# A change to a kernel

A Trainium2 kernel in raw Bass. Each change is traced through the code before it is run; then its result is given, and at the end why.

## The inputs

The reference program's inputs, by name, type and shape:

~~~text
L0_attn_x: float32 [1, 2048, 128]
L0_attn_time_decay: float32 [128, 1]
L0_attn_time_first: float32 [128, 1]
L0_attn_time_mix: float32 [1, 1, 128]
L0_attn_Wk: float32 [128, 128]
L0_attn_Wv: float32 [128, 128]
L0_attn_Wr: float32 [128, 128]
L0_attn_Wo: float32 [128, 128]
L0_ffn_Wg: float32 [128, 8]
L0_ffn_bg: float32 [8]
L0_ffn_W1: float32 [8, 128, 512]
L0_ffn_b1: float32 [8, 512]
L0_ffn_W2: float32 [8, 512, 128]
L0_ffn_b2: float32 [8, 128]
L0_ffn_Ws1: float32 [1, 128, 512]
L0_ffn_bs1: float32 [1, 512]
L0_ffn_Ws2: float32 [1, 512, 128]
L0_ffn_bs2: float32 [1, 128]
L0_c: float32 [1, 128]
L0_wmod: float32 [128, 768]
L1_attn_Wq: float32 [128, 128]
L1_attn_bq: float32 [128]
L1_attn_Wk: float32 [128, 128]
L1_attn_bk: float32 [128]
L1_attn_Wv: float32 [128, 128]
L1_attn_bv: float32 [128]
L1_ffn_router_w: float32 [8, 128]
L1_ffn_wg: float32 [8, 128, 512]
L1_ffn_wu: float32 [8, 128, 512]
L1_ffn_wd: float32 [8, 512, 128]
L1_c: float32 [1, 128]
L1_wmod: float32 [128, 768]
~~~

## The kernel

This version passes the check below. Parts that the changes do not touch are left out, as marked.

~~~python
from contextlib import ExitStack, contextmanager
import concourse.bass as bass
from concourse import mybir
F32 = mybir.dt.float32
BF16 = mybir.dt.bfloat16
I32 = mybir.dt.int32
ALU = mybir.AluOpType
ACT = mybir.ActivationFunctionType
AX = mybir.AxisListType
D = 128
NT = 2048
TB = 512
NB = NT // TB
NTILE = NT // 128
E = 8
F = 512
FC = F // 128
H = 16
DK = D // H
# ... lines 20 to 33 left out
XW = 256
XT = 2 * NT // XW + E - 1
XB = 4
XG = 6
NCHUNK = 2 * XT
WX = F + FC * D + FC + D
TD, TF, TM, C0, C1, BQ, BK = range(7)
SA, CA, GA, SB, CB, GB = range(6)
class Shared:
    pass
def blk(b, n=TB):
    return slice(b * n, (b + 1) * n)
def rows_stats(dve, S, k, b):
    n = NB * k + b + 1
    for u in range(4):
        last = dve.bn_stats(S.stats[:, 4 * b + u, :], S.x_tok[:, 4 * b + u, :])
    last.then_inc(S.ln_stats, 1)
    dve.wait_ge(S.ln_stats, n)
    for u in range(4):
        last = dve.bn_aggr(S.moments[:, 4 * b + u, :], S.stats[:, 4 * b + u, :])
    last.then_inc(S.ln_moments, 1)
# ... lines 55 to 61 left out
def rows_normal(eng, S, k, b):
    eng.wait_ge(S.ln_root, NB * k + b + 1)
    for u in range(4):
        t = 4 * b + u
        last = eng.tensor_scalar(S.hn[:, t, :], S.x_tok[:, t, :], S.moments[:, t, 0:1], S.inv_sd[:, t:t + 1], ALU.subtract, ALU.mult)
    last.then_inc(S.hn_ready, 1)
def rows_turn(pe, S, k, b, bank):
    n = NB * k + b + 1
    pe.wait_ge(S.hn_ready, n)
    if n > 2:
        pe.wait_ge(S.h_ready, n - 2)
    for u in range(4):
        last = pe.transpose(bank[:, blk(u, 128)], S.hn[:, 4 * b + u, :], S.ident)
    last.then_inc(S.hn_turned, 1)
# ... lines 76 to 80 left out
    def link(ins):
        S.linked += 1
        ins.then_inc(S.link_sem, 1)
        eng.wait_ge(S.link_sem, S.linked)
    return link
def router_block(pe, S, logits_ps, router_w, k, b, done):
    pe.wait_ge(S.h_ready, NB * k + b + 1)
    for u in range(4):
        t = 4 * b + u
        last = pe.matmul(logits_ps[:, blk(t, E)], h_tile(S, k, t), router_w, start=True, stop=True)
    last.then_inc(done, 1)
def stage_mix(nc, S, A):
    with ExitStack() as ctx:
        sb = lambda n, s, d=F32: ctx.enter_context(nc.sbuf_tensor(n, s, d))
        ps = lambda n: ctx.enter_context(nc.psum_tensor(n, [128, TB], F32))
# ... lines 96 to 98 left out
        w_out = sb("w_out", [128, D])
        small = sb("small", [128, 16])
# ... lines 101 to 115 stand in the diff
        logits_ps, mod_ps = ps("logits0"), ps("mod_ps")
        decay, first, one_m_tm = small[:, 0:1], small[:, 1:2], small[:, 2:3]
        silu_c, c_exp = small[:, 4:6], small[:, 6:8]
        mods = S.mod[:, :].rearrange("p (l m) -> p l m", l=2)
        sem = S.sem
        w_in, wmix_in, c_exped, silu_done, mod_mm = sem("w_in"), sem("wmix_in"), sem("c_exped"), sem("silu_done"), sem("mod_mm")
# ... lines 122 to 128 stand in the diff
        def _(pool):
            pool.wait_ge(S.one_set, 1)
            for b in range(NB):
                rows_root(pool, S, 0, b)
            def bound_k(b):
                pool.wait_ge(k_copied, b + 1)
# ... lines 135 to 159 stand in the diff
            sp.dma_start(S.cols[:, :], A["cols"]).then_inc(S.cols_in, 16)
            sp.dma_start(S.x_tok[:, blk(0, 4), :], A["x_rows"][:, blk(0, 4), :]).then_inc(S.x_in[0], 16)
            sp.dma_start(wmod[:, 0, 0:2 * D], A["wmod"][:, 0, 0:2 * D]).then_inc(w_in, 16)
            sp.dma_start(S.consts[:, 0:128], A["consts"][:, 0:128]).then_inc(S.ident_in, 16)
            for b in range(1, NB):
                sp.dma_start(S.x_tok[:, blk(b, 4), :], A["x_rows"][:, blk(b, 4), :]).then_inc(S.x_in[b], 16)
# ... lines 166 to 168 left out
            sp.dma_start(S.wr0[:, :], A["wg0"]).then_inc(S.rest_in, 16)
# ... lines 170 to 175 stand in the diff
                             S.hn[:, blk(b, 4), :]).then_inc(S.h_stored, 16)
        @block.tensor
        def _(pe):
# ... lines 179 to 181 left out
            pe.wait_ge(w_in, 16)
# ... lines 183 to 188 left out
            def kvr(b):
                pe.wait_ge(S.h_ready, b + 1)
                for j, bank in enumerate((k_ps, v_ps, r_ps)):
                    if b:
                        pe.wait_ge((k_copied, kv_done, r_read)[j], b)
# ... lines 194 to 204 stand in the diff
            pe.wait_ge(S.rest_in, 64)
# ... lines 206 to 212 left out
            for n, j in enumerate((GA, GB, 6 + GB)):
                last = pe.matmul(mod_ps[:, 128 + 128 * n:256 + 128 * n], S.mod[:, j:j + 1].to_broadcast([128, 128]), S.ident,
                                 start=True, stop=True)
# ... lines 216 to 229 stand in the diff
            act.activation(c_exp, S.cols[:, C0:C1 + 1], ACT.Exp, scale=-1.0).then_inc(c_exped, 1)
            act.activation(first, S.cols[:, TF:TF + 1], ACT.Exp).then_inc(coef, 1)
            act.activation(decay, S.cols[:, TD:TD + 1], ACT.Exp).then_inc(coef, 1)
            act.wait_ge(coef, 2)
            act.activation(decay, decay, ACT.Exp, scale=-1.0).then_inc(coef, 1)
            act.wait_ge(S.one_set, 1)
# ... lines 236 to 266 stand in the diff
            dve.memset(sum_kv[:, 0:1], 0.0)
            dve.memset(sum_k[:, 0:1], 0.0)
            link(dve.memset(decay_row[:, :], 0.0))
# ... lines 270 to 274 left out
            dve.wait_ge(coef, 3)
            link(dve.tensor_scalar(decay_row[:, :], decay_row[:, :], decay, None, ALU.add))
            def stats(b):
# ... lines 278 to 308 left out
            def out_weights():
# ... lines 310 to 355 stand in the diff
                                   S.bgB[:, :].unsqueeze(1).to_broadcast([128, NTILE, E]), ALU.add))
def top2_vector(dve, S, link, R, layer):
    wide = lambda a: a.unsqueeze(2).to_broadcast([128, NTILE, E])
    rev = S.rev.unsqueeze(1).to_broadcast([128, NTILE, E])
# ... lines 360 to 365 left out
    def pick(src, top, hot):
# ... lines 367 to 375 left out
class Routing:
    def __init__(self, sb, k):
# ... lines 378 to 383 left out
        self.top1 = sb(f"rt{k}_top1", [128, NTILE])
        self.top2 = sb(f"rt{k}_top2", [128, NTILE])
def stage_gelu_moe(nc, S, A):
    with ExitStack() as ctx:
# ... lines 388 to 395 stand in the diff
        hit = sb("hit0", [128, 128])
# ... lines 397 to 408 left out
        chunk_f = sb("chunk_f0", [128, 2, NTILE])
        in_chunk = sb("in_chunk0", [128, 2, NTILE, NCHUNK])
        tagged = sb("tagged0", [128, 2, NTILE, 2, NCHUNK])
        row_f = sb("row_f0", [128, 2, NCHUNK])
        gates = sb("gates0", [128, NCHUNK])
        from_row = sb("from_row0", [128, NCHUNK], I32)
# ... lines 415 to 421 stand in the diff
        hid_sb = sb("hid_sb", [128, FC, TB])
        hid = [S.sd[:, blk(f)] for f in range(FC)] + [hid_sb[:, f, :] for f in range(FC)]
        in_part = S.y_tok
# ... lines 425 to 428 left out
        turn_ps, slot_ps = aside[:, 128:256], aside[:, 256:384]
        offset_ps, total_ps, start_ps, passed_ps = aside[:, 384:385], aside[:, 385:386], aside[:, 386:387], aside[:, 388:388 + XT + XB]
        map_ps = aside[:, 416:416 + 2 * NCHUNK]
        part_iota, chunk_iota = maps[:, 0:128], maps[:, 128:128 + NCHUNK]
# ... lines 433 to 469 stand in the diff
            def turn_sel():
                pe.wait_ge(sorted_0, 1)
                pe.transpose(turn_ps, R.gate[:, :, :].rearrange("p e c -> p (e c)"), S.ident).then_inc(turned_0, 1)
# ... lines 473 to 482 left out
            def turn_slots():
                pe.wait_ge(sorted_0, 2)
                pe.wait_ge(w_row_ready, 1)
                pe.transpose(slot_ps, rank[:, :], S.ident).then_inc(turned_0, 1)
# ... lines 487 to 492 stand in the diff
                if n == 3:
                    last.then_inc(mapped, 1)
            def hidden_shared(b, f):
# ... lines 496 to 498 left out
                pe.matmul(hid_ps[n % 4][:, :], ws[:, blk(f, 128)], h_block(S, 1, b), start=True, stop=True).then_inc(hid_ready, 1)
# ... lines 500 to 580 left out
        def _(act):
# ... lines 582 to 584 left out
            for n in range(NB * FC):
# ... lines 586 to 588 left out
                act.activation(hid[n % (2 * FC)], hid_ps[n % 4][:, :], ACT.Gelu,
                               bias=ws[:, F + FC * D + n % FC:F + FC * D + n % FC + 1]).then_inc(gelu_done, 1)
            act.wait_ge(shared_used, NB * 4)
            for t in range(XT):
# ... lines 593 to 595 left out
                for f in range(FC):
                    act.wait_ge(hid_ready, FC * (NB + t) + f + 1)
                    act.activation(hid[FC * p + f][:, 0:XW], hid_ps[f][:, 0:XW], ACT.Gelu,
                                   bias=w[:, F + FC * D + f:F + FC * D + f + 1]).then_inc(gelu_done, 1)
        @block.vector
        def _(dve):
# ... lines 602 to 636 left out
            link(dve.tensor_copy(chunk_f[:, :, :], slot_chunk[:, :, :]))
            def add_shared(b):
                dve.wait_ge(shared_used, 4 * (b + 1))
# ... lines 640 to 650 stand in the diff
                                      part_iota.unsqueeze(1).to_broadcast([128, 8, 128]), ALU.is_equal).then_inc(tags_ready, 1)
            add_shared(0)
            dve.wait_ge(mapped, 1)
            row_ps, gate_ps = map_ps[:, 0:NCHUNK], map_ps[:, NCHUNK:2 * NCHUNK]
# ... lines 655 to 669 left out
            def scale(t):
# ... lines 671 to 689 left out
        def _(pool):
# ... lines 691 to 699 left out
            def scatter(t):
                pool.wait_ge(y_scaled, t + 1)
# ... lines 702 to 707 stand in the diff
                gather(t)
            for t in range(XT):
                if t + XG - 1 < XT:
                    gather(t + XG - 1)
                scatter(t)
Q_PARTS = (0, 0, 0, 1, 1, 2)
K_PARTS = (0, 1, 2, 0, 1, 0)
KP = DK * len(Q_PARTS)
KM = KP + 3
VW = DK + 1
HEAD_B = 64
def stage_qkv(nc, S, A):
# ... lines 720 to 747 stand in the diff
                    sp.dma_start(A["qk_parts"][j].rearrange("s d h t -> (d h) s t")[:, :, blk(b)],
# ... lines 749 to 755 stand in the diff
                    n = 2 * b + j
                    if n >= 2:
                        pe.wait_ge(rest_done, n - 1)
                    pe.matmul(qk_ps[j][:, :], wqkv[:, j, :], h_block(S, 2, b), start=True, stop=True).then_inc(qk_mm, 1)
# ... lines 760 to 764 left out
            def place(b):
                for j in range(2):
                    pe.wait_ge(part3, 2 * b + j + 1)
                    for p in range(2):
                        n = 4 * b + 2 * j + p
                        if n >= 2:
                            pe.wait_ge(placed, n - 1)
                        for s in range(3):
                            last = pe.matmul(pick_ps[n % 2][0:HEAD_B + KP, :], pick[:, j, p, s, :], parts[:, b % 2, j, s, :],
                                             start=(s == 0), stop=(s == 2))
                        last.then_inc(picked, 1)
            def turn(b):
                rows_turn(pe, S, 2, b, turn_ps[b % 2])
            turn(0)
            turn(1)
# ... lines 780 to 786 stand in the diff
            place(1)
            project(3)
            place(2)
# ... lines 790 to 795 stand in the diff
                act.activation(h_block(S, 2, b), turn_ps[b % 2][:, :], ACT.Identity, bias=S.mod[:, 6 + SA:7 + SA],
                               scale=S.mod[:, 6 + CA:7 + CA]).then_inc(S.h_ready, 1)
            def place(b):
                for j, op in enumerate((S.qop, S.kop)):
                    for p in range(2):
                        n = 4 * b + 2 * j + p
                        act.wait_ge(picked, n + 1)
                        rows = slice(0, HEAD_B + KP)
                        if j == 0:
                            act.activation(op[rows, p, blk(b)], pick_ps[n % 2][rows, :], ACT.Copy).then_inc(placed, 1)
                        else:
                            act.activation(op[rows, p, blk(b)], pick_ps[n % 2][rows, :], ACT.Identity,
                                           bias=one_col[rows, :]).then_inc(placed, 1)
            def first_parts(b):
                for j in range(2):
# ... lines 811 to 815 left out
                    act.activation(parts[:, b % 2, j, 0, :], qk_ps[j][:, :], ACT.Identity,
                                   bias=S.cols[:, BQ + j:BQ + j + 1]).then_inc(part1, 1)
# ... lines 818 to 830 left out
            for b in range(2, NB):
                first_parts(b)
                second_parts(b)
                place(b - 1)
            place(NB - 1)
        @block.vector
# ... lines 837 to 843 stand in the diff
                link(dve.tensor_tensor(x, x, S.y_tok[0][:, blk(b, 4), :], ALU.add))
                dve.tensor_tensor(x, x, S.y_tok[1][:, blk(b, 4), :], ALU.add).then_inc(S.x_ready, 1)
                dve.wait_ge(S.x_ready, NB + b + 1)
                rows_stats(dve, S, 2, b)
            def split(b):
                for j in range(2):
                    n = 2 * b + j
                    dve.wait_ge(part1, n + 1)
                    dve.scalar_tensor_tensor(rest[:, b % 2, j, :], qk_ps[j][:, :], S.cols[:, BQ + j:BQ + j + 1], parts[:, b % 2, j, 0, :],
                                             ALU.add, ALU.subtract).then_inc(rest_done, 1)
# ... lines 854 to 858 left out
                for j in range(2):
                    n = 2 * b + j
                    dve.wait_ge(part2, n + 1)
                    dve.tensor_tensor(parts[:, b % 2, j, 2, :], rest[:, b % 2, j, :], parts[:, b % 2, j, 1, :],
                                      ALU.subtract).then_inc(part3, 1)
            add_rows(0)
            add_rows(1)
            rows_normal(dve, S, 2, 0)
# ... lines 867 to 876 stand in the diff
        def _(pool):
# ... lines 878 to 880 left out
NU = len(UNITS)
TURN_DELAY = 3
HALVES = 2
# ... lines 884 to 890 left out
FIRST_STEP = [min(s for s, x in enumerate(STEPS) if x[0] == u) for u in range(NU)]
LAST_STEP = [max(s for s, x in enumerate(STEPS) if x[0] == u) for u in range(NU)]
# ... lines 893 to 909 left out
def interleave():
    seen, mask, tail, move, round_trip = 0.06, 0.55, 0.17, 0.1, 6.0
    taken, drawn, given, used = [None] * NCH, [None] * (QUAD * NS), [None] * (2 * NS), [None] * (HALVES * NS)
    copied, rows, turned, parts = [None] * NU, [None] * NU, [None] * NU, [None] * NU
# ... lines 914 to 922 left out
    while n <= NCH or m < 2 * NS or h < HALVES * NS:
# ... lines 924 to 949 left out
        if h < HALVES * NS and drawn[QUAD * (h // HALVES) + 3] is not None:
            u = STEPS[h // HALVES][0]
            first = h // HALVES == FIRST_STEP[u] and u
# ... lines 953 to 955 left out
        if not now:
            pick = min(ready, key=lambda k: ready[k])
            pe = ready[pick]
        elif "turn" in now:
            pick = "turn"
        elif "products" in now and dve > pe + 1.2 and act > pe + 0.8:
            pick = "products"
        elif "chunk" in now and ("scores" not in now or dve <= act):
            pick = "chunk"
        else:
            pick = "scores" if "scores" in now else "products"
# ... lines 967 to 1006 left out
def stage_attention(nc, S, A):
    with ExitStack() as ctx:
        sb = lambda n, s, d=F32: ctx.enter_context(nc.sbuf_tensor(n, s, d))
        ps = lambda n, s: ctx.enter_context(nc.psum_tensor(n, s, F32))
# ... lines 1011 to 1017 stand in the diff
        max_parts = sb("max_parts", [128, 2, 2, 3, 2, 4], BF16)
        max_turned = sb("max_turned", [48, 2, 128], BF16)
        probs = sb("probs", [128, NPROBS, QUAD, TB])
# ... lines 1021 to 1030 stand in the diff
        turn_ready, turn_done, max_stored = sem("turn_ready"), sem("turn_done"), sem("max_stored")
        max_rows_in = [sem(f"max_rows_in{k}") for k in range(ROWS_AHEAD)]
# ... lines 1033 to 1035 left out
        divided, o_turned, logits_done = sem("divided"), sem("o_turned"), sem("logits1")
        block = ctx.enter_context(nc.Block())
# ... lines 1038 to 1046 stand in the diff
                sp.dma_start(A["max_rows"][u].rearrange("a s p (r q) -> (a s p r) q", q=128),
                             max_turned[:, u % 2, :]).then_inc(max_stored, 16)
# ... lines 1049 to 1057 left out
            def sums(u):
                g = UNITS[u][1]
                sp.wait_ge(o_out[0], 64 * (u // 2 + 1))
                sp.wait_ge(o_out[1], 64 * ((u + 1) // 2))
                sp.dma_start(num[:, blk(g)], A["attn_sums"][:, 0:DK, blk(g)]).then_inc(sums_in[g], 16)
                sp.dma_start(den[:, blk(g)], A["attn_sums"][:, DK:VW, blk(g)].to_broadcast([H, DK, TB])).then_inc(sums_in[g], 16)
            for kind, u in dma_order:
                if kind == 0:
                    max_rows(u)
                else:
# ... lines 1068 to 1070 left out
                    if u == 0:
                        sp.dma_start(A["slots"].bitcast(I32).rearrange("(e r) w -> r e w", e=E),
                                     A["empty_slots"].unsqueeze(1).to_broadcast([ST * 128, E, ROW])).then_inc(S.dram_init, 16)
                        sp.dma_start(A["y_sum"].bitcast(I32).rearrange("(c p) w -> p c w", p=128),
# ... lines 1075 to 1081 stand in the diff
            def rows_max(a):
                return slice(HEAD_B * a, HEAD_B * a + KM)
            loaded = set([0])
            def chunk(n):
# ... lines 1086 to 1092 left out
                bank = max_ps[n % 2]
# ... lines 1094 to 1141 left out
            def products(h):
                s, half = h // HALVES, h % HALVES
                u, kind, kt, off = STEPS[s]
                i, g = UNITS[u]
                first, end = s == FIRST_STEP[u], s == LAST_STEP[u]
                if half == 0:
                    if first and u:
                        pe.wait_ge(o_free, u)
                    pe.wait_ge(st_free, QUAD * (s + 1))
                if kind == "diag":
                    pieces = [(kt + r, 128 * r, 128 * (r + 1)) for r in (2 * half, 2 * half + 1)]
                else:
                    middle = (off + TB) // 2
                    pieces = [(kt, (off, middle)[half], (middle, TB)[half])]
                for k, (tile, start, stop) in enumerate(pieces):
                    for j in range(QUAD):
                        last = pe.matmul(o_ps[32 * j:32 * j + VW, start:stop], S.v_all[:, tile, QUAD * i + j, :],
                                         probs[:, s % NPROBS, j, start:stop], start=(first and half == 0 and k == 0),
                                         stop=(end and half == HALVES - 1))
                last.then_inc(probs_free, 1)
# ... lines 1162 to 1323 left out
def stage_swiglu_moe(nc, S, A):
    with ExitStack() as ctx:
        sb = lambda n, s, d=F32: ctx.enter_context(nc.sbuf_tensor(n, s, d))
        ps = lambda n: ctx.enter_context(nc.psum_tensor(n, [128, TB], F32))
        R = S.R1
        token_id = S.token_id
# ... lines 1330 to 1349 left out
        y_tok = sb("y_tok", [128, NTILE, D])
# ... lines 1351 to 1359 left out
        turn_ps = y_ps[1][:, 0:128]
# ... lines 1361 to 1363 left out
        sem = S.sem
# ... lines 1365 to 1594 left out
def build(nc, A):
    with ExitStack() as ctx:
        S = Shared()
        sb = lambda n, s, d=F32: ctx.enter_context(nc.sbuf_tensor(n, s, d))
        S.sem = lambda n: ctx.enter_context(nc.semaphore(n))
        S.x_tok = sb("x_tok", [128, NTILE, D])
        S.hn = sb("hn", [128, NTILE, D])
        S.hT = [sb(f"hT{n}", [128, NT + 1]) for n in range(2)]
        S.sd = sb("sd_s", [128, NT])
        S.xc = sb("xc_s", [128, NT])
        S.y_tok = [S.xc[:, :].rearrange("p (t d) -> p t d", d=D), sb("y_second", [128, NTILE, D])[:, :, :]]
        S.stats = sb("stats", [128, NTILE, 6])
# ... lines 1607 to 1613 stand in the diff
        S.cols = sb("cols_s", [128, 7])
        S.mod = sb("mod_s", [128, 12])
        S.mean_w = sb("mean_w", [128, 128])
        S.consts = sb("consts_s", [128, A["consts"].shape[1]])
        S.ident = S.consts[:, 0:128]
        S.same_expert = S.consts[:, 128:256]
        S.earlier_tile = S.consts[:, 256:384]
        S.rev = S.consts[:, 384:392]
        at = 393 + ROUNDS
        S.earlier_expert, S.tile_sizes = S.consts[:, at:at + 128], S.consts[:, at + 128:at + 128 + E]
        at += 128 + E
        S.tile_numbers, S.row_number = S.consts[:, at:at + XT + XB], S.consts[:, at + XT + XB:at + XT + XB + 1]
        S.last_expert_row = S.consts[:, at + XT + XB + 1:at + XT + XB + 2]
        S.bits = sb("bits", [128, (ROUNDS + 1) * NCAND], I32)
        S.cols_in, S.const_in, S.ident_in = S.sem("cols_in"), S.sem("const_in"), S.sem("ident_in")
        S.one_set, S.rest_in, S.h_stored = S.sem("one_set"), S.sem("rest_in"), S.sem("h_stored")
        S.to_exp, S.exped = S.sem("to_exp"), S.sem("exped")
        S.token_id = sb("token_id", [128, NTILE], I32)
        S.dram_init = S.sem("dram_init")
        S.link_sem, S.linked = S.sem("link"), 0
        S.y_in = [S.sem(f"y_in{b}") for b in range(NB)]
        S.x_ready, S.h_ready = S.sem("x_ready"), S.sem("h_ready")
        S.ln_stats, S.ln_moments, S.ln_eps, S.ln_root = S.sem("ln_stats"), S.sem("ln_moments"), S.sem("ln_eps"), S.sem("ln_root")
        S.hn_ready, S.hn_turned = S.sem("hn_ready"), S.sem("hn_turned")
        S.x_in = [S.sem(f"x_in{b}") for b in range(NB)]
        stage_mix(nc, S, A)
        S.kop = sb("kop", [128, NPAIR, NT], BF16)
        S.k_ones = S.sem("k_ones")
# ... lines 1642 to 1674 left out
    both = lambda n, m: np.concatenate([g[f"L0_ffn_{n}"], g[f"L0_ffn_{m}"]], axis=0)
# ... lines 1676 to 1683 left out
    maps = np.concatenate([wide(part), wide(np.arange(NCHUNK)), 1 + 2 * NT + part[:, None] + 128 * np.arange(NCHUNK)[None, :],
                           1 + row_of, 1 + NT + row_of], axis=1).astype(f32)
# ... lines 1686 to 1705 left out
    A = {n: nc.dram_tensor(f"in_{n}", a.shape, F32, kind="ExternalInput").ap() for n, a in arrays.items()}
# ... lines 1707 to 1714 left out
        A[n] = nc.dram_tensor(f"in_{n}", a.shape, I32, kind="ExternalInput").ap()
    later_query = np.where(part[None, :] < part[:, None], -BIG, 0.0)
    arrays["causal_t"] = cc(np.stack([np.tile(later_query[:, None, :], (1, 4, 1)), np.tile(np.eye(128)[:, None, :], (1, 4, 1))], axis=1)
                            .astype(ml_dtypes.bfloat16))
    A["causal_t"] = nc.dram_tensor("in_causal_t", (128, 2, 4, 128), BF16, kind="ExternalInput").ap()
    pick = np.zeros((128, 2, 2, 3, HEAD_B + KP), ml_dtypes.bfloat16)
    for j, rows in enumerate((Q_PARTS, K_PARTS)):
# ... lines 1722 to 1727 left out
    A["pick"] = nc.dram_tensor("in_pick", pick.shape, BF16, kind="ExternalInput").ap()
    arrays["one_col"] = cc(((part % HEAD_B >= KP) & (part % HEAD_B < KM)).astype(f32)[:, None])
    A["one_col"] = nc.dram_tensor("in_one_col", (128, 1), F32, kind="ExternalInput").ap()
    A["h_rows0"] = nc.dram_tensor("h_rows0", (NT, D), F32, kind="Internal").ap()
    A["y_two0"] = nc.dram_tensor("y_two0", (1 + 2 * NT + NCHUNK * 128, D), F32, kind="Internal").ap()
# ... lines 1733 to 1741 left out
~~~

## The check

Each version is built for the chip and then run in the instruction-level simulator with its race detector on. The run must end, and the outputs must be finite and agree with the reference within bounds. A version can fail by a data race, a semaphore race, a deadlock, NaN or inf, wrong values, a read of memory that it has not written, or a refusal by the build. The simulator fills memory that was never written with NaN and refuses most reads of bytes that still belong to an earlier tile.

## Change 1, to the kernel above

~~~diff
--- before.py
+++ after.py
@@ -101,15 +101,16 @@
         k_raw = sb("k_raw", [128, 2, TB])
         kf = sb("kf", [128, 2, TB])
         k_exp = sb("k_exp", [128, 2, TB])
-        r_exp = sb("r_exp", [128, 2, TB])
+        r_exp = sb("r_exp", [128, TB])
         kv = sb("kv", [128, 2, TB])
         r_plus_1 = sb("r_plus_1", [128, 2, TB])
         sum_kv = sb("sum_kv", [128, NT + 1])
         sum_k = sb("sum_k", [128, NT + 1])
         decay_row = sb("decay_row", [128, TB])
-        kv_first = sb("kv_first", [128, TB])
-        wkv = sb("wkv", [128, TB])
-        wk = sb("wk", [128, TB])
+        kv_first = sb("kv_first", [128, 2, TB])
+        k_first = sb("k_first", [128, 2, TB])
+        wkv = sb("wkv", [128, 2, TB])
+        wk = sb("wk", [128, 2, TB])
         rwkv = sb("rwkv", [128, 2, TB])
         turn_ps = [ps("turn0"), ps("turn1")]
         k_ps, v_ps, r_ps, o_ps = ps("k_ps"), ps("v_ps"), ps("r_ps"), ps("o_ps")
@@ -122,7 +123,8 @@
         coef, kvr_ready, k_copied, kmin_done = sem("coef"), sem("kvr_ready"), sem("k_copied"), sem("kmin_done")
         mods_done, w_ready = sem("mods_done"), sem("w_ready")
         kr_exped, kv_done, r_read, rwkv_ready, o_ready = sem("kr_exped"), sem("kv_done"), sem("r_read"), sem("rwkv_ready"), sem("o_ready")
-        scanned, kv_firsted, wkv_ready, r_plus = sem("scanned"), sem("kv_firsted"), sem("wkv_ready"), sem("r_plus")
+        scanned, summed, kv_firsted, wkv_ready, r_plus = sem("scanned"), sem("summed"), sem("kv_firsted"), sem("wkv_ready"), sem("r_plus")
+        k_firsted, wk_added, wk_ready, x_placed = sem("k_firsted"), sem("wk_added"), sem("wk_ready"), sem("x_placed")
         logits_done = sem("logits0")
         block = ctx.enter_context(nc.Block())
         @block.gpsimd
@@ -135,25 +137,33 @@
                 if b >= 2:
                     pool.wait_ge(kr_exped, b - 1)
                 pool.tensor_scalar(kf[:, b % 2, :], k_raw[:, b % 2, :], 60.0, None, ALU.min).then_inc(kmin_done, 1)
-            def weigh_first(b):
-                pool.wait_ge(kv_done, b + 1)
-                pool.tensor_scalar(kv_first[:, :], kv[:, b % 2, :], first, None, ALU.mult).then_inc(kv_firsted, 1)
+            def weigh(b):
+                pool.wait_ge(k_firsted, b + 1)
+                pool.wait_ge(summed, b + 1)
+                if b >= 2:
+                    pool.wait_ge(rwkv_ready, b - 1)
+                pool.tensor_tensor(wk[:, b % 2, :], k_first[:, b % 2, :], sum_k[:, blk(b)], ALU.add).then_inc(wk_added, 1)
+                pool.wait_ge(wk_added, b + 1)
+                pool.wait_ge(r_plus, b + 1)
+                pool.tensor_tensor(wk[:, b % 2, :], wk[:, b % 2, :], r_plus_1[:, b % 2, :], ALU.mult).then_inc(wk_ready, 1)
             def add_before(b):
                 pool.wait_ge(kv_firsted, b + 1)
                 pool.wait_ge(scanned, b + 1)
-                if b:
-                    pool.wait_ge(rwkv_ready, b)
-                pool.tensor_tensor(wkv[:, :], kv_first[:, :], sum_kv[:, blk(b)], ALU.add).then_inc(wkv_ready, 1)
-            pool.wait_ge(coef, 3)
+                if b >= 2:
+                    pool.wait_ge(rwkv_ready, b - 1)
+                pool.tensor_tensor(wkv[:, b % 2, :], kv_first[:, b % 2, :], sum_kv[:, blk(b)], ALU.add).then_inc(wkv_ready, 1)
             bound_k(0)
+            bound_k(1)
+            weigh(0)
+            add_before(0)
             for b in range(NB):
-                weigh_first(b)
+                if b + 2 < NB:
+                    bound_k(b + 2)
                 if b + 1 < NB:
-                    bound_k(b + 1)
-                add_before(b)
+                    weigh(b + 1)
+                    add_before(b + 1)
                 if b:
                     rows_root(pool, S, 1, b - 1)
-                    rows_normal(pool, S, 1, b - 1)
             rows_root(pool, S, 1, NB - 1)
         @block.sync
         def _(sp):
@@ -170,6 +180,16 @@
             sp.dma_start(S.bgB[:, :], A["bg0"].to_broadcast([128, E])).then_inc(S.rest_in, 16)
             sp.dma_start(S.consts[:, 128:], A["consts"][:, 128:]).then_inc(S.const_in, 16)
             sp.dma_start(S.bits[:, :], A["bits"]).then_inc(S.const_in, 16)
+            sp.dma_start(S.ws[:, :], A["wx0"][E * 128:(E + 1) * 128, :]).then_inc(S.ws_in, 16)
+            sp.dma_start(S.b2s[:, :, :], A["bs2"]).then_inc(S.ws_in, 16)
+            sp.dma_start(S.maps[:, :], A["maps0"]).then_inc(S.ws_in, 16)
+            sp.dma_start(S.wqkv[:, :, :], A["wqkv"]).then_inc(S.qkv_in, 16)
+            sp.dma_start(S.bvB[:, :], A["bv"].to_broadcast([128, D])).then_inc(S.qkv_in, 16)
+            sp.dma_start(S.pick[:, :, :, :, :], A["pick"]).then_inc(S.qkv_in, 16)
+            sp.dma_start(S.one_col[:, :], A["one_col"]).then_inc(S.qkv_in, 16)
+            sp.dma_start(S.causal_t[:, :, :, :], A["causal_t"]).then_inc(S.causal_in, 16)
+            sp.dma_start(S.wr1[:, :], A["wr1"]).then_inc(S.causal_in, 16)
+            sp.dma_start(S.token_id[:, :], A["token_id"]).then_inc(S.causal_in, 16)
             for b in range(NB):
                 sp.wait_ge(S.hn_ready, NB + b + 1)
                 sp.dma_start(A["h_rows0"].rearrange("(p t) d -> p t d", t=NTILE)[:, blk(b, 4), :],
@@ -194,11 +214,12 @@
                     pe.matmul(bank[:, :], w_now[:, j, :], h_block(S, 0, b), start=True, stop=False)
                     pe.matmul(bank[:, :], w_before[:, j, :], S.hT[0][:, blk(b)], start=False, stop=True).then_inc(kvr_ready, 1)
             def out(b):
-                pe.wait_ge(rwkv_ready, b + 1)
                 if b:
                     pe.wait_ge(S.x_ready, b)
+                pe.matmul(o_ps[:, :], S.ident, S.x_tok[:, blk(b, 4), :], start=True, stop=False)
+                pe.wait_ge(rwkv_ready, b + 1)
                 for u in range(4):
-                    last = pe.matmul(o_ps[:, blk(u, 128)], rwkv[:, b % 2, blk(u, 128)], w_out[:, :], start=True, stop=True)
+                    last = pe.matmul(o_ps[:, blk(u, 128)], rwkv[:, b % 2, blk(u, 128)], w_out[:, :], start=False, stop=(u == 3))
                 last.then_inc(o_ready, 1)
             pe.wait_ge(w_ready, 2)
             kvr(0)
@@ -216,14 +237,16 @@
             last.then_inc(mod_mm, 1)
             pe.wait_ge(w_ready, 3)
             for b in range(NB):
-                if b and b + 1 < NB:
-                    kvr(b + 1)
+                if b + 2 < NB:
+                    kvr(b + 2)
+                if b >= 2:
+                    rows_turn(pe, S, 1, b - 2, turn_ps[b % 2])
                 out(b)
-                if b:
-                    rows_turn(pe, S, 1, b - 1, turn_ps[(b - 1) % 2])
-                    router_block(pe, S, logits_ps, S.wr0[:, :], 1, b - 1, logits_done)
-            rows_turn(pe, S, 1, NB - 1, turn_ps[(NB - 1) % 2])
-            router_block(pe, S, logits_ps, S.wr0[:, :], 1, NB - 1, logits_done)
+                if b >= 2:
+                    router_block(pe, S, logits_ps, S.wr0[:, :], 1, b - 2, logits_done)
+            for b in (NB - 2, NB - 1):
+                rows_turn(pe, S, 1, b, turn_ps[b % 2])
+                router_block(pe, S, logits_ps, S.wr0[:, :], 1, b, logits_done)
         @block.scalar
         def _(act):
             act.wait_ge(S.cols_in, 16)
@@ -236,31 +259,68 @@
             def place(k, b, scale, shift):
                 act.wait_ge(S.hn_turned, NB * k + b + 1)
                 act.activation(h_block(S, k, b), turn_ps[b % 2][:, :], ACT.Identity, bias=shift, scale=scale).then_inc(S.h_ready, 1)
-            def exponents(b):
+            def copy_k(b):
                 act.wait_ge(kvr_ready, 3 * b + 1)
                 if b >= 2:
-                    act.wait_ge(rwkv_ready, b - 1)
+                    act.wait_ge(kmin_done, b - 1)
                 act.activation(k_raw[:, b % 2, :], k_ps[:, :], ACT.Copy).then_inc(k_copied, 1)
+            def exp_k(b):
+                act.wait_ge(kmin_done, b + 1)
+                if b >= 2:
+                    act.wait_ge(summed, b - 1)
+                    act.wait_ge(kv_done, b - 1)
+                    act.wait_ge(wk_ready, b - 1)
+                act.activation(k_exp[:, b % 2, :], kf[:, b % 2, :], ACT.Exp).then_inc(kr_exped, 1)
+                act.wait_ge(kr_exped, b + 1)
+                act.activation(k_first[:, b % 2, :], k_exp[:, b % 2, :], ACT.Identity, bias=S.tiny[:, :], scale=first).then_inc(k_firsted, 1)
+            def exp_r(b):
                 act.wait_ge(kvr_ready, 3 * b + 3)
-                act.activation(r_exp[:, b % 2, :], r_ps[:, :], ACT.Exp, scale=-1.0).then_inc(r_read, 1)
+                if b:
+                    act.wait_ge(r_plus, b)
+                act.activation(r_exp[:, :], r_ps[:, :], ACT.Exp, scale=-1.0).then_inc(r_read, 1)
                 act.wait_ge(r_read, b + 1)
-                act.activation(r_plus_1[:, b % 2, :], r_exp[:, b % 2, :], ACT.Identity, bias=S.one[:, :]).then_inc(r_plus, 1)
-                act.wait_ge(kmin_done, b + 1)
-                act.activation(k_exp[:, b % 2, :], kf[:, b % 2, :], ACT.Exp).then_inc(kr_exped, 1)
+                if b >= 2:
+                    act.wait_ge(wk_ready, b - 1)
+                act.activation(r_plus_1[:, b % 2, :], r_exp[:, :], ACT.Identity, bias=S.one[:, :]).then_inc(r_plus, 1)
+            def weigh_first(b):
+                act.wait_ge(kv_done, b + 1)
+                if b >= 2:
+                    act.wait_ge(wkv_ready, b - 1)
+                act.activation(kv_first[:, b % 2, :], kv[:, b % 2, :], ACT.Identity, bias=S.zero[:, :], scale=first).then_inc(kv_firsted, 1)
+            def keep_x(b):
+                act.wait_ge(o_ready, b + 1)
+                act.activation(S.x_tok[:, blk(b, 4), :], o_ps[:, :].rearrange("p (t d) -> p t d", d=D), ACT.Copy).then_inc(S.x_ready, 1)
             act.wait_ge(mods_done, 2)
             for b in range(NB):
                 place(0, b, S.mod[:, CA:CA + 1], S.mod[:, SA:SA + 1])
-            exponents(0)
-            exponents(1)
+            act.wait_ge(coef, 3)
+            copy_k(0)
+            exp_k(0)
+            exp_r(0)
+            copy_k(1)
+            weigh_first(0)
+            exp_k(1)
+            exp_r(1)
             act.wait_ge(mods_done, 3)
             for b in range(NB):
+                if b + 1 < NB:
+                    weigh_first(b + 1)
                 if b + 2 < NB:
-                    exponents(b + 2)
+                    copy_k(b + 2)
+                if b >= 2:
+                    place(1, b - 2, S.mod[:, CB:CB + 1], S.mod[:, SB:SB + 1])
+                if b + 2 < NB:
+                    exp_k(b + 2)
+                    exp_r(b + 2)
+                keep_x(b)
+            for b in (NB - 2, NB - 1):
                 place(1, b, S.mod[:, CB:CB + 1], S.mod[:, SB:SB + 1])
         @block.vector
         def _(dve):
             link = make_link(dve, S)
             dve.memset(S.minus_half[:, :], -0.5)
+            dve.memset(S.zero[:, :], 0.0)
+            dve.memset(S.tiny[:, :], 1e-9)
             dve.memset(S.one[:, :], 1.0).then_inc(S.one_set, 1)
             dve.memset(S.mean_w[:, :], 1.0 / D)
             dve.memset(S.hT[0][:, 0:1], 0.0)
@@ -310,46 +370,45 @@
                 dve.wait_ge(mod_mm, 3)
                 link(dve.tensor_copy(S.gate_rows[:, :, :], mod_ps[:, 128:512].rearrange("p (g d) -> p g d", g=3)))
                 dve.tensor_tensor(w_out[:, :], wmix[:, 3, :], S.gate_rows[:, 0, :], ALU.mult).then_inc(w_ready, 1)
-            def products(b):
+            def sums(b):
+                new = slice(1 + b * TB, 1 + (b + 1) * TB)
                 dve.wait_ge(kr_exped, b + 1)
+                if b:
+                    dve.wait_ge(summed, b)
+                    dve.wait_ge(scanned, b)
+                dve.tensor_tensor_scan(sum_k[:, new], decay_row[:, :], k_exp[:, b % 2, :], sum_k[:, b * TB:b * TB + 1],
+                                       ALU.mult, ALU.add).then_inc(summed, 1)
                 dve.wait_ge(kvr_ready, 3 * b + 2)
+                if b >= 2:
+                    dve.wait_ge(kv_firsted, b - 1)
                 dve.tensor_tensor(kv[:, b % 2, :], k_exp[:, b % 2, :], v_ps[:, :], ALU.mult).then_inc(kv_done, 1)
                 dve.wait_ge(kv_done, b + 1)
-            def scans(b):
-                new = slice(1 + b * TB, 1 + (b + 1) * TB)
-                if b:
-                    dve.wait_ge(scanned, b)
                 dve.tensor_tensor_scan(sum_kv[:, new], decay_row[:, :], kv[:, b % 2, :], sum_kv[:, b * TB:b * TB + 1],
                                        ALU.mult, ALU.add).then_inc(scanned, 1)
-                link(dve.tensor_tensor_scan(sum_k[:, new], decay_row[:, :], k_exp[:, b % 2, :], sum_k[:, b * TB:b * TB + 1],
-                                            ALU.mult, ALU.add))
             def quotient(b):
-                link(dve.scalar_tensor_tensor(wk[:, :], k_exp[:, b % 2, :], first, sum_k[:, blk(b)], ALU.mult, ALU.add))
-                dve.wait_ge(r_plus, b + 1)
-                link(dve.scalar_tensor_tensor(wk[:, :], wk[:, :], 1e-9, r_plus_1[:, b % 2, :], ALU.add, ALU.mult))
-                link(dve.reciprocal(wk[:, :], wk[:, :]))
+                dve.wait_ge(wk_ready, b + 1)
+                link(dve.reciprocal(wk[:, b % 2, :], wk[:, b % 2, :]))
                 dve.wait_ge(wkv_ready, b + 1)
                 if b >= 2:
                     dve.wait_ge(o_ready, b - 1)
-                dve.tensor_tensor(rwkv[:, b % 2, :], wkv[:, :], wk[:, :], ALU.mult).then_inc(rwkv_ready, 1)
-                dve.wait_ge(rwkv_ready, b + 1)
-            def add_to_x(b):
-                dve.wait_ge(o_ready, b + 1)
-                x = S.x_tok[:, blk(b, 4), :]
-                dve.tensor_tensor(x, x, o_ps[:, :].rearrange("p (t d) -> p t d", d=D), ALU.add).then_inc(S.x_ready, 1)
+                dve.tensor_tensor(rwkv[:, b % 2, :], wkv[:, b % 2, :], wk[:, b % 2, :], ALU.mult).then_inc(rwkv_ready, 1)
+            def stats_again(b):
                 dve.wait_ge(S.x_ready, b + 1)
                 rows_stats(dve, S, 1, b)
-            products(0)
-            scans(0)
+            sums(0)
             modulations()
-            quotient(0)
+            sums(1)
             out_weights()
-            for b in range(1, NB):
-                products(b)
-                scans(b)
-                add_to_x(b - 1)
+            for b in range(NB):
+                if b and b + 1 < NB:
+                    sums(b + 1)
+                if b >= 2:
+                    rows_normal(dve, S, 1, b - 2)
                 quotient(b)
-            add_to_x(NB - 1)
+                if b:
+                    stats_again(b - 1)
+            rows_normal(dve, S, 1, NB - 2)
+            stats_again(NB - 1)
             rows_normal(dve, S, 1, NB - 1)
             dve.wait_ge(logits_done, NB)
             link(dve.tensor_tensor(S.R0.p[:, :, :], logits_ps[:, 0:128].rearrange("p (t e) -> p t e", e=E),
@@ -388,8 +447,7 @@
         sb = lambda n, s, d=F32: ctx.enter_context(nc.sbuf_tensor(n, s, d))
         ps = lambda n: ctx.enter_context(nc.psum_tensor(n, [128, TB], F32))
         R = S.R0
-        maps = sb("maps0", [128, 128 + 2 * NCHUNK + 2 * NTILE])
-        b2s = sb("b2s", [1, 4, D])
+        maps, b2s, ws = S.maps, S.b2s, S.ws
         b2g = sb("b2g", [1, 4, D])
         one_row = sb("one_row", [1, 128])
         w2g = sb("w2g", [128, FC, D])
@@ -415,7 +473,6 @@
         to_row = sb("to_row0", [128, NCHUNK], I32)
         x_rows = sb("x_rows0", [128, XG, 2, D])
         x_slots = sb("x_slots0", [128, 3, XW])
-        ws = sb("w_shared", [128, WX])
         wx = [sb(f"wx_{p}", [128, WX]) for p in range(XB)]
         y_tmp = sb("y_tmp", [128, 2, D])
         y_rows = sb("y_rows0", [128, 3, 2, D])
@@ -433,37 +490,28 @@
         spare_row = maps[:, 128 + NCHUNK:128 + 2 * NCHUNK]
         row_tag = maps[:, 128 + 2 * NCHUNK:].rearrange("p (k t) -> p k t", k=2)
         sem = S.sem
-        ws_in, ws_gated = sem("ws_in"), sem("ws_gated")
+        ws_in, ws_gated = S.ws_in, sem("ws_gated")
         sorted_0, turned_0 = sem("sorted0"), sem("turned0")
         counted, totalled = sem("counted0"), sem("totalled0")
         w_row_ready = sem("w_row")
         tags_ready, mapped, rows_ready = sem("tags0"), sem("mapped0"), sem("rows_ready0")
+        in_chunk_ready, tagged_1 = sem("in_chunk_ready"), sem("tagged_1")
         wx_in = [sem(f"wx_in{p}") for p in range(XB)]
         x_in = [sem(f"x_in0_{p}") for p in range(XG)]
         x_turned, x_copied = sem("x_turned0"), sem("x_copied0")
         hid_ready, gelu_done = sem("hid_ready0"), sem("gelu0")
         shared_used, shared_read = sem("shared_used"), sem("shared_read")
         y_ready, y_based, y_scaled = sem("y_ready0"), sem("y_based0"), sem("y_scaled0")
-        y_out = [sem(f"y_out0_{p}") for p in range(3)]
+        y_out = S.y_out
         block = ctx.enter_context(nc.Block())
         @block.sync
         def _(sp):
-            sp.dma_start(ws[:, :], A["wx0"][E * 128:(E + 1) * 128, :]).then_inc(ws_in, 16)
-            sp.dma_start(b2s[:, :, :], A["bs2"]).then_inc(ws_in, 16)
-            sp.dma_start(maps[:, :], A["maps0"]).then_inc(ws_in, 16)
             sp.wait_ge(w_row_ready, 1)
             for t in range(XT):
                 if t >= XB:
                     sp.wait_ge(y_scaled, t - XB + 1)
                 row = sp.value_load(w_row[0:1, t:t + 1], min_val=0, max_val=(E - 1) * 128)
                 sp.dma_start(wx[t % XB][:, :], A["wx0"][bass.ds(row, 128), :]).then_inc(wx_in[t % XB], 16)
-            for p in range(3):
-                sp.wait_ge(y_out[p], 32 * len(range(p, XT, 3)))
-            for b in range(NB):
-                for k in range(2):
-                    sp.dma_start(S.y_tok[k][:, blk(b, 4), :],
-                                 A["y_two0"][1 + k * NT:1 + (k + 1) * NT, :].rearrange("(p t) d -> p t d", t=NTILE)[:, blk(b, 4), :]
-                                 ).then_inc(S.y_in[b], 16)
         @block.tensor
         def _(pe):
             pe.wait_ge(S.const_in, 32)
@@ -487,6 +535,8 @@
             def maps_of(n):
                 k, half = n // 2, n % 2
                 pe.wait_ge(tags_ready, n + 1)
+                if k:
+                    pe.wait_ge(tagged_1, 2)
                 for t in range(8 * half, 8 * half + 8):
                     last = pe.matmul(map_ps, in_part[k][:, t, :], tagged[:, k, t, :, :].rearrange("p a c -> p (a c)"),
                                      start=(n == 0 and t == 0), stop=(n == 3 and t == NTILE - 1))
@@ -640,11 +690,13 @@
                 x = S.x_tok[:, blk(b, 4), :]
                 dve.tensor_tensor(x, x, shared_ps[b % 3][:, :].rearrange("p (t d) -> p t d", d=D), ALU.add).then_inc(shared_read, 1)
             wide_c = lambda a, n: a.unsqueeze(2).to_broadcast([128, n, NCHUNK])
-            for k, top in enumerate((R.top1, R.top2)):
-                link(dve.tensor_tensor(in_chunk[:, k, :, :], wide_c(chunk_f[:, k, :], NTILE),
-                                       chunk_iota.unsqueeze(1).to_broadcast([128, NTILE, NCHUNK]), ALU.is_equal))
-                for c, tag in enumerate((row_tag[:, k, :], top[:, :])):
-                    link(dve.tensor_tensor(tagged[:, k, :, c, :], in_chunk[:, k, :, :], wide_c(tag, NTILE), ALU.mult))
+            for k in range(2):
+                dve.tensor_tensor(in_chunk[:, k, :, :], wide_c(chunk_f[:, k, :], NTILE),
+                                  chunk_iota.unsqueeze(1).to_broadcast([128, NTILE, NCHUNK]), ALU.is_equal).then_inc(in_chunk_ready, 1)
+            dve.wait_ge(in_chunk_ready, 2)
+            for c, tag in enumerate((row_tag[:, 0, :], R.top1[:, :])):
+                link(dve.tensor_tensor(tagged[:, 0, :, c, :], in_chunk[:, 0, :, :], wide_c(tag, NTILE), ALU.mult))
+            for k in range(2):
                 for half in range(2):
                     ts = slice(8 * half, 8 * half + 8)
                     dve.tensor_tensor(in_part[k][:, ts, :], part_f[:, k, ts].unsqueeze(2).to_broadcast([128, 8, 128]),
@@ -702,6 +754,10 @@
                 for c in range(2):
                     pool.indirect_dma_start(A["y_two0"], bass.IndirectOffsetOnAxis(to_row[:, 2 * t + c:2 * t + c + 1], 0),
                                             y_rows[:, t % 3, c, :], None).then_inc(y_out[t % 3], 16)
+            pool.wait_ge(in_chunk_ready, 2)
+            for c, tag in enumerate((row_tag[:, 1, :], R.top2[:, :])):
+                pool.tensor_tensor(tagged[:, 1, :, c, :], in_chunk[:, 1, :, :], tag.unsqueeze(2).to_broadcast([128, NTILE, NCHUNK]),
+                                   ALU.mult).then_inc(tagged_1, 1)
             pool.wait_ge(S.h_stored, 16 * NB)
             pool.wait_ge(rows_ready, 3)
             for t in range(XG - 1):
@@ -720,28 +776,29 @@
     with ExitStack() as ctx:
         sb = lambda n, s, d=F32: ctx.enter_context(nc.sbuf_tensor(n, s, d))
         ps = lambda n: ctx.enter_context(nc.psum_tensor(n, [128, TB], F32))
-        wqkv = sb("wqkv", [128, 3, D])
-        bvB = sb("bvB", [128, D])
+        wqkv, bvB, pick, one_col = S.wqkv, S.bvB, S.pick, S.one_col
         rest = sb("qk_rest", [128, 2, 2, TB])
         parts = sb("parts_sb", [128, 2, 2, 3, TB], BF16)
-        pick = sb("pick", [128, 2, 2, 3, HEAD_B + KP], BF16)
-        one_col = sb("one_col", [128, 1])
         turn_ps = [ps("turn3a"), ps("turn3b")]
         qk_ps = [ps("qk0"), ps("qk1")]
         v_ps = [ps("v0"), ps("v1")]
         pick_ps = [ps("pick0"), ps("pick1")]
         sem = S.sem
-        w_in, qk_mm, part1, rest_done, part2, part3 = (
-            sem("w_in3"), sem("qk_mm"), sem("part1"), sem("rest_done"), sem("part2"), sem("part3"))
-        pick_in, picked, placed = sem("pick_in"), sem("picked"), sem("placed")
+        qk_mm, part1, rest_done, part2, part3 = (
+            sem("qk_mm"), sem("part1"), sem("rest_done"), sem("part2"), sem("part3"))
+        picked, placed = sem("picked"), sem("placed")
         v_mm, v_done = sem("v_mm"), sem("v_done")
         block = ctx.enter_context(nc.Block())
+        def load_y(eng, k):
+            for p in range(3):
+                eng.wait_ge(S.y_out[p], 32 * len(range(p, XT, 3)))
+            for b in range(NB):
+                eng.dma_start(S.y_tok[k][:, blk(b, 4), :],
+                              A["y_two0"][1 + k * NT:1 + (k + 1) * NT, :].rearrange("(p t) d -> p t d", t=NTILE)[:, blk(b, 4), :]
+                              ).then_inc(S.y_in[b], 16)
         @block.sync
         def _(sp):
-            sp.dma_start(wqkv[:, :, :], A["wqkv"]).then_inc(w_in, 16)
-            sp.dma_start(bvB[:, :], A["bv"].to_broadcast([128, D])).then_inc(w_in, 16)
-            sp.dma_start(pick[:, :, :, :, :], A["pick"]).then_inc(pick_in, 16)
-            sp.dma_start(one_col[:, :], A["one_col"]).then_inc(pick_in, 16)
+            load_y(sp, 0)
             for b in range(NB):
                 for j in range(2):
                     sp.wait_ge(part3, 2 * b + j + 1)
@@ -749,7 +806,7 @@
                                  parts[:, b % 2, j, :, :]).then_inc(S.parts_out[b % 2], 16)
         @block.tensor
         def _(pe):
-            pe.wait_ge(w_in, 32)
+            pe.wait_ge(S.qkv_in, 64)
             def project(b):
                 pe.wait_ge(S.h_ready, 2 * NB + b + 1)
                 for j in range(2):
@@ -780,7 +837,6 @@
             project(0)
             turn(2)
             project(1)
-            pe.wait_ge(pick_in, 32)
             turn(3)
             place(0)
             project(2)
@@ -790,6 +846,7 @@
             place(3)
         @block.scalar
         def _(act):
+            load_y(act, 1)
             act.wait_ge(S.k_ones, NQ)
             def shift(b):
                 act.wait_ge(S.hn_turned, 2 * NB + b + 1)
@@ -837,7 +894,7 @@
         def _(dve):
             link = make_link(dve, S)
             dve.memset(S.v_all[:, :, :, DK:VW], 1.0)
-            dve.wait_ge(w_in, 32)
+            dve.wait_ge(S.qkv_in, 64)
             def add_rows(b):
                 dve.wait_ge(S.y_in[b], 32)
                 x = S.x_tok[:, blk(b, 4), :]
@@ -867,10 +924,10 @@
             add_rows(2)
             rows_normal(dve, S, 2, 1)
             add_rows(3)
+            rows_normal(dve, S, 2, 2)
             split(0)
-            rows_normal(dve, S, 2, 2)
+            rows_normal(dve, S, 2, 3)
             split(1)
-            rows_normal(dve, S, 2, 3)
             split(2)
             split(3)
         @block.gpsimd
@@ -1011,7 +1068,7 @@
         num, den = S.sd, S.hT[0]
         o_sb = S.xc[:, 0:2 * TB].rearrange("p (a t) -> p a t", a=2)
         chunk_max = sb("chunk_max", [128, 2, 4, NB + 1, 2, 2])
-        causal_t = sb("causal_t", [128, 2, 4, 128], BF16)
+        causal_t, wr1 = S.causal_t, S.wr1
         later, same = causal_t[:, 0, :, :], causal_t[:, 1, :, :]
         neg_max = sb("neg_max", [128, 2, 4, 2, 2])
         max_rest = sb("max_rest", [128, 4, 2, 2])
@@ -1021,10 +1078,9 @@
         max_ps = [ps(f"max{n}", [128, 2, TB]) for n in range(2)]
         st_ps = [ps(f"st{n}", [128, TB]) for n in range(3)]
         o_ps = ps("o_acc", [128, TB])
-        wr1 = sb("wr1", [128, E])
         o_turn_ps, h_turn_ps, logits_ps = max_ps[0][:, 0, :], max_ps[0][:, 1, :], max_ps[1][:, 0, 0:128]
         sem = S.sem
-        causal_in, o_zeroed = sem("causal_in"), sem("o_zeroed")
+        o_zeroed = sem("o_zeroed")
         ops_in = [None] + [sem(f"ops_in{i}") for i in range(1, NQ)]
         scores_ready, chunk_done = sem("scores_ready"), sem("chunk_done")
         neg_max_ready, split, parts_ready = sem("neg_max"), sem("max_split"), sem("max_parts")
@@ -1038,9 +1094,6 @@
         slots, dma_order, late = interleave()
         @block.sync
         def _(sp):
-            sp.dma_start(causal_t[:, :, :, :], A["causal_t"]).then_inc(causal_in, 16)
-            sp.dma_start(wr1[:, :], A["wr1"]).then_inc(causal_in, 16)
-            sp.dma_start(S.token_id[:, :], A["token_id"]).then_inc(causal_in, 16)
             def max_rows(u):
                 i, g = UNITS[u]
                 sp.wait_ge(turn_done, u + 1)
@@ -1075,7 +1128,7 @@
                                      A["empty_slots"][0:128, 0:D].unsqueeze(1).to_broadcast([128, NTILE + ST, D])).then_inc(S.dram_init, 16)
         @block.tensor
         def _(pe):
-            pe.wait_ge(causal_in, 48)
+            pe.wait_ge(S.causal_in, 48)
             pe.wait_ge(o_zeroed, 3)
             def rows(a):
                 return slice(HEAD_B * a, HEAD_B * a + KP)
@@ -1607,7 +1660,16 @@
         S.moments = sb("moments", [128, NTILE, 2])
         S.inv_sd = sb("inv_sd", [128, NTILE])
         S.minus_half = sb("minus_half", [128, 4])
-        S.one = sb("one", [128, 1])
+        S.one, S.zero, S.tiny = sb("one", [128, 1]), sb("zero", [128, 1]), sb("tiny", [128, 1])
+        S.ws, S.b2s = sb("w_shared", [128, WX]), sb("b2s", [1, 4, D])
+        S.maps = sb("maps0", [128, 128 + 2 * NCHUNK + 2 * NTILE])
+        S.wqkv, S.bvB = sb("wqkv", [128, 3, D]), sb("bvB", [128, D])
+        S.pick = sb("pick", [128, 2, 2, 3, HEAD_B + KP], BF16)
+        S.one_col = sb("one_col", [128, 1])
+        S.causal_t = sb("causal_t", [128, 2, 4, 128], BF16)
+        S.wr1 = sb("wr1", [128, E])
+        S.ws_in, S.qkv_in, S.causal_in = S.sem("ws_in"), S.sem("qkv_in"), S.sem("causal_in")
+        S.y_out = [S.sem(f"y_out0_{p}") for p in range(3)]
         S.gate_rows = sb("gate_rows", [128, 3, D])
         S.wr0, S.bgB = sb("wg0", [128, E]), sb("bgB", [128, E])
         S.R0, S.R1 = Routing(sb, 0), Routing(sb, 1)
~~~

### Trace

1. The hunks, in order.
- Mix buffers: `r_exp` becomes single; `kv_first`, `wkv` and `wk` become double; `k_first` is new.
- Mix semaphores: `summed`, `k_firsted`, `wk_added`, `wk_ready` and `x_placed` are new.
- Pool: `weigh` replaces `weigh_first`; `rows_normal` leaves Pool; the wait on `coef` goes.
- SP: ten loads for later stages move into mix, on `ws_in`, `qkv_in`, `causal_in`.
- PE: `out` adds x through the identity into `o_ps`; loop order changes.
- ACT: `copy_k`, `exp_k`, `exp_r`, `weigh_first`, `keep_x`; `zero` and `tiny` are memset on DVE.
- DVE: `sums`, `quotient`, `stats_again`, all of `rows_normal`.
- Gelu stage: buffers move to `S`; `tagged[:, 1]` moves to Pool; the `y_tok` loads leave.
- QKV stage: `load_y` on SP and ACT; waits on `qkv_in`; `rows_normal` reordered.
- Attention and build: names move to `S`.

2. Does the chain deadlock at its start? ACT runs `copy_k(0)`, `exp_k(0)` (needs `kmin_done` 1 from `bound_k(0)`), `exp_r(0)`, `copy_k(1)`. Pool's `bound_k(1)` needs `k_copied` 2, which needs nothing more from Pool. `weigh_first(0)` needs `kv_done` 1 from `sums(0)`, whose waits are `kr_exped` 1 and `kvr_ready` 2. `sums(1)` needs `kr_exped` 2 and `kvr_ready` 5; `kvr(1)` needs only block 0's `k_copied`, `kv_done`, `r_read`. The PE lines around `kvr(1)` are left out, but `modulations` still precedes DVE's second block as before. The start closes.

3. A middle trip. PE at b=1: `kvr(3)` needs `k_copied` 3, `kv_done` 3 and `r_read` 3. `copy_k(3 - 1)` and `exp_r(2)` run in ACT's b=0 trip before `keep_x(0)`; `sums(2)` opens DVE's b=1 trip and needs `kr_exped` 3, hence `kmin_done` 3 from Pool's `bound_k(2)`, issued before `weigh(1)`. `exp_k(2)` asks `wk_ready` 1, which `weigh(0)` gives before that. `keep_x(0)` needs `o_ready` 1: `out(0)` follows `kvr(2)`, which beside `S.h_ready` 3 needs only blocks 0 and 1. No cycle.

4. The last trips. PE b=2: `rows_turn(0)` needs `hn_ready` 5, from DVE b=2, which needs `ln_root` 5 from Pool b=1, after `weigh(2)` and `add_before(2)`; these need `kv_firsted` 3 (ACT b=1) and `scanned` 3 (DVE b=1). PE b=3: `rows_turn(1)` needs `hn_ready` 6 (DVE b=3), `ln_root` 6 from Pool b=2, which sits behind `add_before(3)`: `kv_firsted` 4 comes first in ACT's b=2 trip, after `sums(3)`. `router_block` for block 1 needs `h_ready` 6, from ACT b=3's `place(1, 1)`, ahead of `keep_x(3)`. The tail turns need `hn_ready` 7 and 8, each behind `stats_again`. All are reachable.

5. Are the buffers reused safely?
- `kf`: `kr_exped` b-1. `k_raw`: `kmin_done` b-1.
- `k_exp`: `summed`, `kv_done` and `wk_ready` at b-1; the last implies `k_firsted`.
- `k_first` and `r_plus_1`: `wk_ready` b-1.
- `r_exp`, now single: `act.wait_ge(r_plus, b)`.
- `kv`: `kv_firsted` b-1 plus `scanned` b. `kv_first`: `wkv_ready` b-1.
- `wk` and `wkv`: `rwkv_ready` b-1. `rwkv`: `o_ready` b-1.

For b=2 each count is 1, meaning block 0 has been consumed. Pool's in-place multiply waits on `wk_added` b+1, a semaphore wait between the two dependent Pool instructions. Every reuse is fenced.

6. New operands. `first`, `S.tiny` and `S.zero` are `[128, 1]` SBUF pointers on ACT. `tiny` and `zero` are written by DVE ahead of the `one` memset carrying `one_set`, which ACT waits for; `first` is covered by ACT's `coef` waits. Pool touches SBUF only. `(k_exp*first + 1e-9 + sum_k)*r_plus_1` equals the old expression.

7. Does the sum in `o_ps` hold? `pe.matmul(o_ps[:, :], S.ident, S.x_tok[:, blk(b, 4), :], start=True, stop=False)` writes all 512 columns, one 2 KiB bank. The Trainium skill's PSUM page says the first clears the bits and overwrites, and later matmuls without that flag add where bits are set; the four `start=False` products therefore add to x. The earlier content was read by `keep_x(b-1)`, fenced by `S.x_ready` b. The moving operand is `[128, 4, 128]` against a `[128, 512]` output: equal counts and order, though the builder's shape test is not printed. `keep_x` overwrites `x_tok` only after `o_ready`, so PE has read it. x's own load reaches PE through the layer-0 statistics and `hn_ready`.

8. Moved loads. `ws_in` carries three increments of 16 as before; `qkv_in` has four and is waited at 64; `causal_in` has three and is waited at 48. ACT's use of `one_col` follows `picked`, which follows PE's wait of 64. Their tensors are allocated in build, so no stage end frees them.

9. `tagged[:, 1]` on Pool: it waits `in_chunk_ready` 2, after both DVE compares, which read `maps` and follow the top-2 work. It gives `tagged_1` 2, and PE's `maps_of` waits for 2 when k=1. Half 0 keeps its links before `tags_ready`.

10. Do the scatters outlive `y_rows`? The gelu stage's SP waits on `y_out` are gone. In QKV, ACT waits for all of `y_out` before its first write to `parts`, and `rest` is written by DVE only after `part1` from ACT. `v_all` is memset by DVE without that wait; its allocation is left out. `y_in[b]` gets 16 from SP and 16 from ACT, waited at 32, the full total.

11. QKV order: `rows_normal(2, 2)` and `(2, 3)` need only `ln_root` and the finished `add_rows`, not any `split`; moving them earlier adds no cycle.

12. Space: persistent growth is about 14 KiB in stages that did not hold those tensors, and mix also gains 8 KiB; no total can be formed from the printed lines.

13. Forecast: no certain fault is found. The first new access to check is the memory behind `y_rows0`: `parts` and `rest` are written only behind `eng.wait_ge(S.y_out[p], ...)` on ACT. Next is the identity matmul into `o_ps`, closed by `pe.wait_ge(S.x_ready, b)`. What remains is unseen space and the allocation of `v_all`. A pass is expected.

Verdict before the run: it passes the check (chance of passing: 74 in 100).

### Result

The version passed the check. It also gave the right result on a Trainium2 chip.

## Why change 1 passed

A near version failed with a data race:

~~~text
PsumBankConflict: PSUM bank conflict (core 0): DVE READ(o_ps) and the earlier Activation READ(o_ps) both use PSUM bank 5, partitions 0-31, and nothing orders them: the earlier instruction is Activation instruction #26 and engine DVE is only synchronized with Activation instructions through #22.
Prior Instruction I-388 : ACT Activation wait:S[o_ready]>=1 out=[dt.float32@x_tok_set:[[2048, 128], [1, 512]]] in=[dt.float32@o_ps_set:[[512, 128], [1, 512]], 0, 1, 0] func=ActivationFunctionType.Copy  update:S[x_ready]++1
Current Instruction I-570 : DVE BNStats wait:S[o_ready]>=1 out=[dt.float32@stats_set:[[96, 128], [1, 6]]] in=[dt.float32@o_ps_set:[[512, 128], [1, 128]]] 
~~~

From that version to this one:

~~~diff
--- before.py
+++ after.py
@@ -44,9 +44,8 @@
 def blk(b, n=TB):
     return slice(b * n, (b + 1) * n)
-def rows_stats(dve, S, k, b, bank=None):
+def rows_stats(dve, S, k, b):
     n = NB * k + b + 1
     for u in range(4):
-        rows = S.x_tok[:, 4 * b + u, :] if bank is None else bank[:, blk(u, 128)]
-        last = dve.bn_stats(S.stats[:, 4 * b + u, :], rows)
+        last = dve.bn_stats(S.stats[:, 4 * b + u, :], S.x_tok[:, 4 * b + u, :])
     last.then_inc(S.ln_stats, 1)
     dve.wait_ge(S.ln_stats, n)
@@ -218,5 +217,4 @@
                 if b:
                     pe.wait_ge(S.x_ready, b)
-                    pe.wait_ge(S.ln_stats, NB + b)
                 pe.matmul(o_ps[:, :], S.ident, S.x_tok[:, blk(b, 4), :], start=True, stop=False)
                 pe.wait_ge(rwkv_ready, b + 1)
@@ -396,9 +394,6 @@
                 dve.tensor_tensor(rwkv[:, b % 2, :], wkv[:, b % 2, :], wk[:, b % 2, :], ALU.mult).then_inc(rwkv_ready, 1)
             def stats_again(b):
-                dve.wait_ge(o_ready, b + 1)
-                rows_stats(dve, S, 1, b, o_ps)
-            def normal_again(b):
                 dve.wait_ge(S.x_ready, b + 1)
-                rows_normal(dve, S, 1, b)
+                rows_stats(dve, S, 1, b)
             sums(0)
             modulations()
@@ -409,11 +404,11 @@
                     sums(b + 1)
                 if b >= 2:
-                    normal_again(b - 2)
+                    rows_normal(dve, S, 1, b - 2)
                 quotient(b)
                 if b:
                     stats_again(b - 1)
-            normal_again(NB - 2)
+            rows_normal(dve, S, 1, NB - 2)
             stats_again(NB - 1)
-            normal_again(NB - 1)
+            rows_normal(dve, S, 1, NB - 1)
             dve.wait_ge(logits_done, NB)
             link(dve.tensor_tensor(S.R0.p[:, :, :], logits_ps[:, 0:128].rearrange("p (t e) -> p t e", e=E),
~~~

The place most easily broken is the new reader of `o_ps`. Once `keep_x` copies `o_ps` to `x_tok` on ACT, the statistics could be taken from either copy: `o_ps` is complete at `o_ready`, `x_tok` only at `x_ready`.

In the version that passes, only ACT reads that bank after the matmuls. DVE starts with `dve.wait_ge(S.x_ready, b + 1)`, which `keep_x` increments, and then reads `S.x_tok[:, 4 * b + u, :]` from SBUF. PE refills the bank only after `pe.wait_ge(S.x_ready, b)`.

The near version called `rows_stats(dve, S, 1, b, o_ps)` after `dve.wait_ge(o_ready, b + 1)`. The message shows both I-388 (ACT, reading) and I-570 (DVE BNStats, reading) waiting on `S[o_ready]>=1`, so nothing orders one against the other, and names PSUM bank 5, partitions 0-31.

The deciding rule is in the message and on the Trainium skill's PSUM page: two different engines on one bank and 32-partition quadrant collide, reads against reads included. The page reports wrong data and status 1004 for such reads on trn2; the near version on a chip is not run.

The trace in hindsight. One sentence of step 5 is false: for b=2 not every count is 1, because `scanned` and `r_plus` are waited at b, which is 2 and means that block 1 too has been scanned and its `r_exp` read; the fences still hold. Step 2's "only" leaves out `pe.wait_ge(S.h_ready, b + 1)` in `kvr`, which ACT's `place(0, b, ...)` loop satisfies before `copy_k(0)`. Step 7 decided it: it closed the refill of `o_ps` with `S.x_ready` and left `keep_x` as the bank's only reader. It did not state the bank rule for two readers, nor quote `dve.wait_ge(S.x_ready, b + 1)` in `stats_again`, the line the near version lacked before its statistics. Steps 2, 10 and 12 rested partly on left-out lines: PE around `kvr(1)`, the allocation of `v_all`, the space total. The pass settles the builder's acceptance of the `[128, 4, 128]` operand, the space, and, for the simulator, `v_all`; the right result on the chip agrees but cannot exclude a rare race.

To carry over. When a change copies a PSUM bank out on one engine and lets another engine use the same values, check that the second reads the copy, or the bank, only after the copy's semaphore, since two engines reading one bank and quadrant at once collide.
